# A change to a kernel

A Trainium2 kernel in raw Bass. Each change is traced through the code before it is run; then its result is given, and at the end why.

## The inputs

The reference program's inputs, by name, type and shape:

~~~text
x: float32 [8, 512, 512]
ctx_1024: float32 [8, 77, 512]
cond_1024: float32 [8, 512]
mask_BxS2_bf1: bool [8, 77]
mask_SxS_bk0: bool [512, 512]
L0_xcond_Wq: float32 [512, 512]
L0_xcond_bq: float32 [512]
L0_xcond_Wkv: float32 [512, 1024]
L0_xcond_bkv: float32 [1024]
L0_xcond_Wp: float32 [512, 512]
L0_xcond_bp: float32 [512]
L0_xcond_Wss_q: float32 [512, 1024]
L0_xcond_bss_q: float32 [1024]
L0_xcond_Wss_kv: float32 [512, 1024]
L0_xcond_bss_kv: float32 [1024]
L1_xcond_adaLN_W: float32 [512, 4608]
L1_xcond_adaLN_b: float32 [4608]
L1_xcond_norm1_w: float32 [512]
L1_xcond_qkv_W: float32 [512, 1536]
L1_xcond_attn_out_W: float32 [512, 512]
L1_xcond_normc_w: float32 [512]
L1_xcond_cq_W: float32 [512, 512]
L1_xcond_ck_W: float32 [512, 512]
L1_xcond_cv_W: float32 [512, 512]
L1_xcond_co_W: float32 [512, 512]
L1_xcond_norm2_w: float32 [512]
L1_xcond_mlp_W1: float32 [512, 2048]
L1_xcond_mlp_b1: float32 [2048]
L1_xcond_mlp_W2: float32 [2048, 512]
L1_xcond_mlp_b2: float32 [512]
~~~

## The kernel

This version passes the check below. Parts that the changes do not touch are left out, as marked.

~~~python
from contextlib import ExitStack
import numpy as np
import concourse.bass as bass
from concourse import mybir
F32 = mybir.dt.float32
F32R = mybir.dt.float32r
BF16 = mybir.dt.bfloat16
U8 = mybir.dt.uint8
ALU = mybir.AluOpType
ACT = mybir.ActivationFunctionType
AX_X = mybir.AxisListType.X
P = 128
B = 8
S = 512
D = 512
L = 77
NH = 16
HD = D // NH
KC = D // P
TT = S // P
HG = P // HD
NG = NH // HG
# ... lines 23 to 31 left out
STEPS = NG * TT
TURN_LAG = HG + 1
ATTEND_LAG = TURN_LAG + HG
# ... lines 35 to 48 left out
def wait_apart(eng, sem, value):
    eng.wait_ge(sem, value)
    eng.sem_inc(PASSED[eng.engine], 1)
# ... lines 52 to 64 left out
def prologue(nc, k):
    with ExitStack() as ctx:
# ... lines 67 to 120 left out
        def _(sp):
# ... lines 122 to 147 left out
            for layer in range(2):
                for m in range(KC):
                    for half in range(2):
                        sp.wait_ge(k_evac, n + 1)
                        sp.dma_start(k.keys[layer][4 * half:4 * half + 4, m].rearrange("b p t -> p b t"),
# ... lines 153 to 197 left out
        def _(dve):
# ... lines 199 to 233 left out
            for n in range(8, 16):
                c, half = (n - 8) // 2, n % 2
                out = ctx_t[:, 1, c, 4 * L * half:4 * L * half + 4 * L].rearrange("p (b t) -> p b t", b=4)
                bs = slice(4 * half, 4 * half + 4)
# ... lines 238 to 252 left out
        def _(pe):
# ... lines 254 to 276 left out
            for n in range(16):
                src = ctx_raw if n < 8 else ctx_nn
                c, half = n % 8 // 2, n % 2
# ... lines 280 to 288 left out
                for j in range(4):
                    last = pe.transpose(tp[n % 4][:, j * L:(j + 1) * L], src[:, 4 * half + j, c * P:(c + 1) * P], k.ident[0:L, 0:L])
# ... lines 291 to 294 left out
            for layer in range(2):
# ... lines 296 to 299 left out
                for i in range(8):
                    n, m, half = layer * 8 + i, i // 2, i % 2
                    if n >= 2:
                        pe.wait_ge(k_evac, n - 1)
                    for c in range(KC):
                        last = pe.matmul(acc[n % 2][:, 0:4 * L], wk[:, c, m * P:(m + 1) * P],
                                         ctx_t[:, 1 - layer, c, 4 * L * half:4 * L * half + 4 * L], start=c == 0, stop=c == KC - 1)
# ... lines 307 to 376 left out
        for n, (_, high, _, scale) in enumerate(chunks):
            act.wait_ge(self.chunk_in[n % 4], 16 * (n // 4 + 1))
            if scale != 1.0:
                act.mul(self.stage[:, n % 4, :], self.stage[:, n % 4, :], scale).then_inc(self.scaled, 1)
                act.wait_ge(self.scaled, 1 + sum(c[3] != 1.0 for c in chunks[:n]))
            act.copy(high, self.stage[:, n % 4, :]).then_inc(self.high_done, 1)
    def low(self, dve, chunks):
        for n, (_, high, low, _) in enumerate(chunks):
            dve.wait_ge(self.high_done, n + 1)
            dve.tensor_tensor(low, self.stage[:, n % 4, :], high.bitcast(F32), ALU.subtract).then_inc(self.low_done, 1)
def weight_chunks(w, cols, high, low, scale=1.0):
    return [(w[c * P:(c + 1) * P, cols], high[:, c, :], low[:, c, :], scale) for c in range(KC)]
class CrossCounts:
    def __init__(self, nc, ctx):
        def count(name, per, unit=1):
            return Count(nc, ctx, f"x_{name}", per, unit)
        self.norm = Norm(nc, ctx, "x")
        self.keys_in = count("keys_in", HG, 16)
        self.vals_in = count("vals_in", 1, 16)
        self.gate_in = count("gate_in", 1, 16)
        self.res_in = count("res_in", 1, 16)
        self.dense_mm = count("dense_mm", 8)
        self.dense_out = count("dense_out", 8)
        self.scored = count("scored", 16)
        self.masked = count("masked", 16)
        self.row_max = count("row_max", 16)
        self.shifted = count("shifted", 16)
        self.exped = count("exped", 16)
        self.summed = count("summed", 16)
        self.inverted = count("inverted", 16)
        self.probs = count("probs", 16)
        self.turned = count("turned", 16)
        self.turned_out = count("turned_out", 16)
        self.attended = count("attended", NG)
        self.att_high = count("att_high", NG)
        self.att_low = count("att_low", NG)
        self.projected = count("projected", TT)
        self.gated = count("gated", TT)
        self.added = count("added", TT)
        self.stored = Count(nc, ctx, "x_stored", 1, 16, base=0)
def cross_phase(nc, k, c, layer, src, dst):
    with ExitStack() as ctx:
        def sb(name, shape, dt=F32):
            return ctx.enter_context(nc.sbuf_tensor(f"x{layer}_" + name, shape, dt))
        def ps(name):
            return ctx.enter_context(nc.psum_tensor(f"x{layer}_ps_" + name, [P, 512], F32))
        off = layer * B
        nm = c.norm
        if layer == 0:
            wq, wo, mod, gate_op = "L0_xcond_Wq", "L0_xcond_Wp", k.mod[0], ALU.add
        else:
            wq, wo, mod, gate_op = "L1_xcond_cq_W", "L1_xcond_co_W", k.mod[2], ALU.mult
        bf = norm_buffers(sb)
        wqh, wql = sb("wqh", [P, KC, D], F32R), sb("wql", [P, KC, D], F32R)
        woh, wol = sb("woh", [P, KC, D], F32R), sb("wol", [P, KC, D], F32R)
        full = sb("full", [P, KC, S])
        xh, xl = sb("xh", [P, KC, S], F32R), sb("xl", [P, KC, S], F32R)
        queries = [sb(f"queries{n}", [P, NG, S]) for n in range(2)]
        keys = [sb(f"keys{n}", [P, NG, GL]) for n in range(2)]
        vals = sb("vals", [L, D])
        scores = sb("scores", [P, 4, GL])
        mx, sums, inv = sb("mx", [P, 2, HG]), sb("sums", [P, STEPS, HG]), sb("inv", [P, STEPS, HG])
        probs = sb("probs", [P, STEPS, GL])
        probs_t = [sb(f"probs_t{n}", [L, HG, S]) for n in range(2)]
        ah, al = [sb(f"ah{n}", [P, NG, S], F32R) for n in range(2)], [sb(f"al{n}", [P, NG, S], F32R) for n in range(2)]
        gate = sb("gate", [P, D])
        gated = sb("gated", [P, 2, D])
        res = sb("res", [P, TT, D])
        bq = sb("bq", [P, KC])
        mask = sb("mask", [P, L])
        if layer == 1:
            mask_u8, ctx_mask = sb("mask_u8", [P, B * L], U8), sb("ctx_mask", [P, B * L])
        dense, score_ps, turn_ps = [ps(f"dense{n}") for n in range(2)], [ps(f"score{n}") for n in range(2)], [ps(f"turn{n}") for n in range(2)]
        att_ps, out_ps = ps("att"), ps("out")
        wt = Weights(nc, ctx, f"x{layer}", res)
        bq_in, keys_zeroed, mask_done = (ctx.enter_context(nc.semaphore(f"x{layer}_{x}")) for x in ("bq_in", "keys_zeroed", "mask_done"))
        mask_in = bq_in
        chunks = weight_chunks(k.ins[wq], slice(0, D), wqh, wql) + weight_chunks(k.ins[wo], slice(0, D), woh, wol)
        def heads4(ap):
            return ap.rearrange("p (h t) -> p h t", h=HG)
# ... lines 457 to 463 stand in the diff
                    if n >= TURN_LAG:
                        turn(b, n - TURN_LAG)
                    elif before:
                        turn(b - 1, n - TURN_LAG + STEPS)
                    if after and n >= QUERY_AT:
                        query(b + 1, (n - QUERY_AT) // 2, (n - QUERY_AT) % 2, 1 - par)
                    g, rest = divmod(n - ATTEND_LAG, HG)
                    if rest == 0 and g >= 0:
# ... lines 472 to 477 stand in the diff
                        project(b - 1, (n - PROJECT_AT) // 2, (n - PROJECT_AT) % 2, 1 - par)
            for n in range(NORM_STAGES):
                norm(0, n)
            for m in range(NG):
                query(0, m, 0, 0)
                query(0, m, 1, 0)
            entry(0, 0, False, True)
            with eng.Fori(0, B // 2 - 1) as j:
                entry(j * 2 + 1, 1, True, True)
                entry(j * 2 + 2, 0, True, True)
            entry(B - 1, 1, True, False)
            for h in range(NH - TURN_LAG, NH):
# ... lines 490 to 501 stand in the diff
                sp.sem_inc(nm.x_in.sem, nm.x_in.credit)
                for q in (c.keys_in, c.vals_in, c.gate_in, c.res_in):
                    sp.sem_inc(q.sem, q.credit)
            def load_x(b):
                wait_apart(sp, c.dense_out.sem, c.dense_out.at(b + off, KC - 8))
                sp.dma_start(bf["x"][:, :, :], row(src, b)).then_inc(nm.x_in.sem, 16)
            def load_keys(b, par):
                wait_apart(sp, c.scored.sem, c.scored.at(b + off, HG - STEPS))
                for r in range(HG):
                    rows = slice(HD * r, HD * r + HD)
                    sp.dma_start(keys[par][rows, :, r * L:(r + 1) * L],
                                 k.keys[layer][bass.ds(b, 1)].rearrange("o g p t -> (o p) g t")[rows]
                                 ).then_inc(c.keys_in.sem, 16)
            def load_vals(b):
                wait_apart(sp, c.attended.sem, c.attended.at(b + off, 0))
                sp.dma_start(vals[:, :], k.vals[layer][bass.ds(b * L, L), :]).then_inc(c.vals_in.sem, 16)
            def load_res(b, first=False):
                if layer == 1:
                    wait_apart(sp, c.gated.sem, c.gated.at(b + off, 0))
                    sp.dma_start(gate[:, :], k.gates[1][bass.ds(b, 1), :].rearrange("o n -> (o n)").partition_broadcast(P)).then_inc(c.gate_in.sem, 16)
                if not (layer == 0 and first):
                    wait_apart(sp, c.stored.sem, c.stored.at(b + off, 0))
                sp.dma_start(res[:, :, :], row(src, b)).then_inc(c.res_in.sem, 16)
            load_x(0)
            wt.load(sp, chunks)
            if layer == 0:
                sp.dma_start(bq[:, :], k.ins["L0_xcond_bq"].rearrange("(c p) -> p c", p=P), allow_slow_non_contiguous=True).then_inc(bq_in, 16)
                sp.dma_start(gate[:, :], k.ins["L0_xcond_bp"].partition_broadcast(P)).then_inc(c.gate_in.sem, 16)
            else:
                sp.dma_start(mask_u8[:, :], k.ins["mask_BxS2_bf1"].rearrange("b s -> (b s)").partition_broadcast(P)).then_inc(mask_in, 16)
# ... lines 532 to 550 stand in the diff
                pool.memset(keys[n][:, :, :], 0.0).then_inc(keys_zeroed, 1)
            if layer == 0:
                for q in (nm.var_eps_done, nm.rstd_done, c.probs, c.added):
                    pool.sem_inc(q.sem, q.credit)
            def norm(b, i):
                if i == 1:
                    norm_rstd(pool, nm, bf, b + off, k.neg_half)
            def normalise(b, n):
                pool.wait_ge(c.inverted.sem, c.inverted.at(b + off, n + 1))
                pool.tensor_tensor(heads4(probs[:, n, :]), heads4(probs[:, n, :]), per_head(inv[:, n, :]), ALU.mult).then_inc(c.probs.sem, 1)
            def score(b, n, par):
                if n:
                    normalise(b, n - 1)
# ... lines 564 to 571 stand in the diff
                pool.tensor_tensor(res[:, t, :], res[:, t, :], gated[:, t % 2, :], ALU.add).then_inc(c.added.sem, 1)
# ... lines 573 to 579 stand in the diff
            if layer == 0:
                for q in (c.dense_out, nm.high, c.exped, c.turned_out, c.att_high):
                    act.sem_inc(q.sem, q.credit)
            wt.high(act, chunks)
            if layer == 0:
                act.wait_ge(bq_in, 16)
            def norm(b, i):
                n = b + off
                if i == NORM_TURN:
                    act.wait_ge(nm.mod_done.sem, nm.mod_done.at(n, 1))
                for ch in norm_chunks(i):
                    act.wait_ge(c.dense_mm.sem, c.dense_mm.at(n, ch + 1))
                    act.wait_ge(nm.low.sem, nm.low.at(n, ch + 1 - KC))
                    act.activation(full[:, ch, :], dense[ch % 2][:, :], ACT.Identity, bias=bf["mod"][:, 1, ch, :],
                                   scale=bf["mod"][:, 0, ch, :]).then_inc(c.dense_out.sem, 1)
# ... lines 595 to 602 stand in the diff
                else:
                    act.copy(queries[par][:, m, :], dense[m % 2][:, :]).then_inc(c.dense_out.sem, 1)
            def score(b, n, par):
                n0 = b + off
                if n % HG == 0:
                    act.wait_ge(c.turned.sem, c.turned.at(n0, n + HG - STEPS))
                act.wait_ge(c.shifted.sem, c.shifted.at(n0, n + 1))
                act.activation(probs[:, n, :], scores[:, n % 4, :], ACT.Exp, scale=SCALE).then_inc(c.exped.sem, 1)
            def turn(b, h):
                n0 = b + off
                if h % HG == 0:
# ... lines 614 to 623 stand in the diff
                for q in (nm.stats_done, nm.mean_var, nm.normed, nm.mod_done, nm.low, c.row_max, c.shifted, c.summed,
                          c.inverted, c.att_low, c.gated):
                    dve.sem_inc(q.sem, q.credit)
            else:
                dve.sem_inc(c.masked.sem, c.masked.credit)
            wt.low(dve, chunks)
            if layer == 1:
                dve.wait_ge(mask_in, 16)
                dve.tensor_scalar(ctx_mask[:, :], mask_u8[:, :], BIG, -BIG, ALU.mult, ALU.add).then_inc(mask_done, 1)
                dve.wait_ge(mask_done, 1)
            def norm(b, i):
                n = b + off
                if i < 2:
                    norm_stats(dve, nm, bf, n, (2 * i, 2 * i + 1))
                if i == 1:
                    mod_copy(dve, nm, bf, mod, b, n, c.dense_out, c.dense_out.at(n, KC - 8))
                if i == 2:
                    norm_apply(dve, nm, bf, n)
                for ch in norm_chunks(i):
                    dve.wait_ge(nm.high.sem, nm.high.at(n, ch + 1))
                    dve.tensor_tensor(xl[:, ch, :], full[:, ch, :], xh[:, ch, :].bitcast(F32), ALU.subtract).then_inc(nm.low.sem, 1)
            def invert(b, n):
                n0 = b + off
                dve.wait_ge(c.exped.sem, c.exped.at(n0, n + 1))
                dve.tensor_reduce(sums[:, n, :], heads4(probs[:, n, :]), AX_X, ALU.add).then_inc(c.summed.sem, 1)
                dve.wait_ge(c.summed.sem, c.summed.at(n0, n + 1))
                dve.wait_ge(c.probs.sem, c.probs.at(n0, n + 1 - STEPS))
                dve.reciprocal(inv[:, n, :], sums[:, n, :]).then_inc(c.inverted.sem, 1)
            def score(b, n, par):
                n0 = b + off
                if n == 0 and layer == 1:
                    dve.wait_ge(c.masked.sem, c.masked.at(b, 0))
                    dve.tensor_copy(mask[:, :], ctx_mask[:, bass.ds(b * L, L)]).then_inc(mask_done, 1)
                    dve.wait_ge(mask_done, b + 2)
                raw, out = heads4(score_ps[n % 2][:, 0:GL]), heads4(scores[:, n % 4, :])
                dve.wait_ge(c.scored.sem, c.scored.at(n0, n + 1))
                dve.wait_ge(c.exped.sem, c.exped.at(n0, n - 3))
                if layer == 1:
                    dve.tensor_tensor(out, raw, mask[:, :].unsqueeze(1).broadcast_to([P, HG, L]), ALU.add).then_inc(c.masked.sem, 1)
                    dve.wait_ge(c.masked.sem, c.masked.at(b, n + 1))
                    raw = out
                dve.tensor_reduce(mx[:, n % 2, :], raw, AX_X, ALU.max).then_inc(c.row_max.sem, 1)
                dve.wait_ge(c.row_max.sem, c.row_max.at(n0, n + 1))
                dve.tensor_tensor(out, raw, per_head(mx[:, n % 2, :]), ALU.subtract).then_inc(c.shifted.sem, 1)
                if n:
# ... lines 669 to 687 stand in the diff
                for q in (c.dense_mm, c.scored, c.turned, c.attended, c.projected):
                    pe.sem_inc(q.sem, q.credit)
            pe.wait_ge(wt.low_done, len(chunks))
            def norm(b, i):
                n = b + off
                if i == NORM_TURN:
                    pe.wait_ge(nm.normed.sem, nm.normed.at(n, TT))
                for ch in norm_chunks(i):
                    pe.wait_ge(c.dense_out.sem, c.dense_out.at(n, ch - 1))
                    for t in range(TT):
                        last = pe.transpose(dense[ch % 2][:, t * P:(t + 1) * P], bf["x"][:, t, ch * P:(ch + 1) * P], k.ident[:, :])
                    last.then_inc(c.dense_mm.sem, 1)
            def query(b, m, half, par):
                n = b + off
                if m == 0 and half == 0:
                    pe.wait_ge(nm.low.sem, nm.low.at(n, KC))
                if half == 0:
                    pe.wait_ge(c.dense_out.sem, c.dense_out.at(n, 4 + m - 1))
                last = split_matmul(pe, dense[m % 2][:, :], [(wqh[:, ch, m * P:(m + 1) * P], wql[:, ch, m * P:(m + 1) * P]) for ch in range(KC)],
                                    [(xh[:, ch, :], xl[:, ch, :]) for ch in range(KC)], half, 2)
                if half:
                    last.then_inc(c.dense_mm.sem, 1)
            def score(b, n, par):
                n0, g, t = b + off, n // HG, n % HG
                if n == 0:
                    pe.wait_ge(c.keys_in.sem, c.keys_in.at(n0, HG))
                if t == 0:
                    pe.wait_ge(c.dense_out.sem, c.dense_out.at(n0, 5 + g))
                freed, fn = (c.shifted, n0) if layer == 0 else (c.masked, b)
                pe.wait_ge(freed.sem, freed.at(fn, n - 1))
                pe.matmul(score_ps[n % 2][:, 0:GL], queries[par][:, g, t * P:(t + 1) * P], keys[par][:, g, :],
                          start=True, stop=True).then_inc(c.scored.sem, 1)
            def turn(b, h):
                n0, g, r = b + off, h // HG, h % HG
                if r == 0:
                    pe.wait_ge(c.probs.sem, c.probs.at(n0, 4 * g + 4))
                pe.wait_ge(c.turned_out.sem, c.turned_out.at(n0, h - 1))
                for t in range(TT):
                    last = pe.transpose(turn_ps[h % 2][0:L, t * P:(t + 1) * P], probs[:, 4 * g + t, r * L:(r + 1) * L], k.ident[:, :])
                last.then_inc(c.turned.sem, 1)
            def attend(b, g, par):
                n0 = b + off
                if g == 0:
                    pe.wait_ge(c.vals_in.sem, c.vals_in.at(n0, 1))
                pe.wait_ge(c.turned_out.sem, c.turned_out.at(n0, HG * g + HG))
                pe.wait_ge(c.att_low.sem, c.att_low.at(n0, g))
                for r in range(HG):
                    h = HG * g + r
                    last = pe.matmul(att_ps[HD * r:HD * r + HD, :], vals[:, h * HD:(h + 1) * HD], probs_t[g % 2][:, r, :],
                                     start=True, stop=True)
                last.then_inc(c.attended.sem, 1)
            def project(b, t, half, par):
                n0 = b + off
                if t == 0 and half == 0:
                    pe.wait_ge(c.att_low.sem, c.att_low.at(n0, NG))
                if half == 0:
                    pe.wait_ge(c.gated.sem, c.gated.at(n0, t))
                last = split_matmul(pe, out_ps[:, :], [(ah[par][:, ch, t * P:(t + 1) * P], al[par][:, ch, t * P:(t + 1) * P]) for ch in range(KC)],
# ... lines 746 to 752 stand in the diff
    with ExitStack() as ctx:
        def sb(name, shape, dt=F32):
            return ctx.enter_context(nc.sbuf_tensor("s_" + name, shape, dt))
        def ps(name):
            return ctx.enter_context(nc.psum_tensor("s_ps_" + name, [P, 512], F32))
        def count(name, per, unit=1, base=None):
            return Count(nc, ctx, "s_" + name, per, unit, base)
        mod = k.mod[1]
        nm = Norm(nc, ctx, "s")
        gate_in, res_in = count("gate_in", 1, 16), count("res_in", 1, 16)
        stored = count("stored", 1, 16, base=0)
        dense_mm = count("dense_mm", 16)
        act_dense = count("act_dense", 8)
        cos_done, shuffled = count("cos_done", 8), count("shuffled", 8)
        sin_done, roped = count("sin_done", 8), count("roped", 8)
        qk_high, qk_low = count("qk_high", 8), count("qk_low", 8)
        stack_in = [count(f"stack_in{w}", 12 * NG, 16) for w in range(2)]
        scored, masked, exped, inverted, probs_done = (count(x, 2 * HS) for x in ("scored", "masked", "exped", "inverted", "probs_done"))
        turned, turned_out = count("turned", 2 * HS), count("turned_out", 2 * HS)
        attended, att_out = count("attended", 2 * NG), count("att_out", 2 * NG)
        projected, gated_done, added = count("projected", TT), count("gated_done", TT), count("added", TT)
        mask_in, mask_done, rope_in, wo_in = (ctx.enter_context(nc.semaphore("s_" + x)) for x in ("mask_in", "mask_done", "rope_in", "wo_in"))
        bf = norm_buffers(sb)
        res = bf["x"]
        wh, wl = sb("wh", [P, KC, 3 * D], F32R), sb("wl", [P, KC, 3 * D], F32R)
        wo = sb("wo", [P, KC, D])
        full = sb("full", [P, 2, S])
        xh, xl = sb("xh", [P, KC, S], F32R), sb("xl", [P, KC, S], F32R)
        rope = sb("rope", [P, 2, S // 2])
        with_cos, swapped = sb("with_cos", [P, 2, S]), sb("swapped", [P, 2, S])
        parts = sb("parts", [P, 2, 2, S], F32R)
        stacks = [sb(f"stack{w}", [3 * HD, 2 * HG, S], F32R) for w in range(2)]
        vals = [sb(f"vals{n}", [P, TT, D]) for n in range(2)]
        mask_add = sb("mask_add", [P, TT, S], BF16)
        scores = sb("scores", [P, 2, S])
        low_score, sums, inv = sb("low_score", [P, PR]), sb("sums", [P, PR]), sb("inv", [P, PR])
        probs = sb("probs", [P, PR, S])
        probs_t = sb("probs_t", [P, HG, KC, S // 2])
        att = sb("att", [P, NG, S])
        gate, gated = sb("gate", [P, D]), sb("gated", [P, 2, D])
        mask_u8 = gated[:, 0, :].bitcast(U8).rearrange("p (t n) -> p t n", t=TT)
        dense, score_ps, turn_ps = [ps(f"dense{n}") for n in range(2)], [ps(f"score{n}") for n in range(2)], [ps(f"turn{n}") for n in range(2)]
        att_ps, out_ps = ps("att"), ps("out")
        wt = Weights(nc, ctx, "s", probs)
        w_qkv = k.ins["L1_xcond_qkv_W"]
        chunks = [(w_qkv[c * P:(c + 1) * P, j * D:(j + 1) * D], wh[:, c, j * D:(j + 1) * D], wl[:, c, j * D:(j + 1) * D],
                   -SCALE if j == 0 else 1.0) for j in range(3) for c in range(KC)]
        def schedule(eng, lag, head, tail, norm_in, norm_out, qk, value, project):
            def entry(b, par, before, after):
                for s in range(HS):
                    head(b, s)
                    if s >= lag:
                        tail(b, s - lag, par)
                    elif before:
                        tail(b - 1, s - lag + HS, 1 - par)
                    if s in (0, 1, 9, 11, 17, 19):
                        qk(b, s // 8 + 1, s // 2 % 2 if s > 1 and s != 9 and s != 17 else 0 if s != 1 else 1)
                    if before and s in (3, 4, 5):
                        for t in {3: (0, 1), 4: (2,), 5: (3,)}[s]:
                            project(b - 1, t)
                    if after and s == 16:
                        norm_in(b + 1)
                    if after and s == 20:
                        norm_out(b + 1)
                    if after and s in (25, 26):
                        qk(b + 1, 0, s - 25)
                    if after and 27 <= s <= 30:
                        value(b + 1, s - 27, 1 - par)
            norm_in(0)
            norm_out(0)
            qk(0, 0, 0)
            qk(0, 0, 1)
            for t in range(TT):
                value(0, t, 0)
            entry(0, 0, False, True)
            with eng.Fori(0, B // 2 - 1) as j:
                entry(j * 2 + 1, 1, True, True)
                entry(j * 2 + 2, 0, True, True)
            entry(B - 1, 1, True, False)
            for s in range(HS - lag, HS):
                tail(B - 1, s, 1)
            for t in range(TT):
                project(B - 1, t)
        def nothing(*_):
            pass
        def dense_slot(kind, i, w=0):
            return {"norm": i, "qk": 4 + w if i == 0 else 8 + 2 * i + w, "value": 6 + i}[kind]
        block = ctx.enter_context(nc.Block())
        @block.sync
        def _(sp):
            for q in (nm.x_in, gate_in, res_in, *stack_in):
                sp.sem_inc(q.sem, q.credit)
            def load_x(b):
                sp.dma_start(bf["x"][:, :, :], row(src, b)).then_inc(nm.x_in.sem, 16)
            def load_res(b):
                wait_apart(sp, gated_done.sem, gated_done.at(b, 0))
                sp.dma_start(gate[:, :], k.gates[0][bass.ds(b, 1), :].rearrange("o n -> (o n)").partition_broadcast(P)).then_inc(gate_in.sem, 16)
                sp.dma_start(res[:, :, :], row(src, b)).then_inc(res_in.sem, 16)
# ... lines 851 to 859 left out
            def entry(b, first, last):
# ... lines 861 to 865 left out
                if last:
                    load_res(b)
                else:
                    load_x(b + 1)
                stack(b, 2)
                stack(b, 3)
                if not last:
                    wait_apart(sp, act_dense.sem, act_dense.at(b + 1, KC))
                    load_res(b)
                    stack(b + 1, 0)
            load_x(0)
# ... lines 877 to 882 left out
            with sp.Fori(1, B - 1) as b:
# ... lines 884 to 886 left out
        def _(pool):
# ... lines 888 to 901 left out
            def tail(b, s, par):
# ... lines 903 to 906 left out
            def project(b, t):
# ... lines 908 to 914 left out
            schedule(pool, 1, nothing, tail, norm_in, nothing, qk, nothing, project)
            pool.wait_ge(stored.sem, stored.at(B - 1, 1))
        @block.scalar
        def _(act):
# ... lines 919 to 921 left out
            def norm_out(b):
                act.wait_ge(nm.mod_done.sem, nm.mod_done.at(b, 1))
                for ch in range(KC):
                    act.wait_ge(dense_mm.sem, dense_mm.at(b, dense_slot("norm", ch) + 1))
# ... lines 926 to 928 left out
            def value(b, t, par):
                u = dense_slot("value", t)
                act.wait_ge(dense_mm.sem, dense_mm.at(b, u + 1))
                act.copy(vals[par][:, t, :], dense[u % 2][:, :]).then_inc(act_dense.sem, 1)
# ... lines 933 to 939 left out
            def tail(b, s, par):
# ... lines 941 to 945 left out
                if r == HG - 1:
                    act.wait_ge(attended.sem, attended.at(b, slot + 1))
                    half = slot % 2 * (S // 2)
                    act.copy(att[:, slot // 2, half:half + S // 2], att_ps[:, 0:S // 2]).then_inc(att_out.sem, 1)
            schedule(act, LAG, head, tail, nothing, norm_out, nothing, value, nothing)
        @block.vector
        def _(dve):
# ... lines 953 to 989 left out
            def head(b, s):
                half = s // HG % 2
                for n in (2 * s, 2 * s + 1):
                    dve.wait_ge(scored.sem, scored.at(b, n + 1))
                    wait_apart(dve, exped.sem, exped.at(b, n - 1))
                    dve.tensor_tensor_reduce(scores[:, n % 2, :], score_ps[n % 2][:, :], mask_add[:, 2 * half + n % 2, :], 1.0, BIG,
                                             ALU.add, ALU.min, low_score[:, n % PR:n % PR + 1]).then_inc(masked.sem, 1)
            def tail(b, s, par):
# ... lines 998 to 1001 left out
            def project(b, t):
# ... lines 1003 to 1007 left out
            schedule(dve, 1, head, tail, norm_in, norm_out, qk_both, nothing, project)
        @block.tensor
        def _(pe):
# ... lines 1011 to 1014 left out
            def dense_free(b, u):
# ... lines 1016 to 1018 left out
                elif 6 <= prev < 10:
                    pe.wait_ge(act_dense.sem, act_dense.at(b, prev - 1))
                elif prev < 0:
# ... lines 1022 to 1037 left out
            def value(b, t, par):
# ... lines 1039 to 1042 left out
            def head(b, s):
                g, half, r = s // (2 * HG), s // HG % 2, s % HG
# ... lines 1045 to 1047 left out
                for n in (2 * s, 2 * s + 1):
                    pe.wait_ge(masked.sem, masked.at(b, n - 1))
                    t, slot = 2 * half + n % 2, g % 2 * HG + r
                    pe.matmul(score_ps[n % 2][:, :], stacks[0][:, slot, t * P:(t + 1) * P], stacks[1][:, slot, :],
                              start=True, stop=True).then_inc(scored.sem, 1)
            def tail(b, s, par):
# ... lines 1054 to 1062 left out
                if r == HG - 1:
# ... lines 1064 to 1067 left out
                    for ch in range(KC):
                        for h in range(HG):
                            last = pe.matmul(att_ps[HD * h:HD * h + HD, 0:S // 2], vals[par][:, ch, (HG * g + h) * HD:(HG * g + h + 1) * HD],
                                             probs_t[:, h, ch, :], start=ch == 0, stop=ch == KC - 1)
                    last.then_inc(attended.sem, 1)
            def project(b, t):
                pe.wait_ge(att_out.sem, att_out.at(b, 2 * NG))
# ... lines 1075 to 1078 left out
            schedule(pe, LAG, head, tail, nothing, norm_out, qk, value, project)
def mlp_phase(nc, k, src, dst):
    with ExitStack() as ctx:
# ... lines 1082 to 1105 left out
        hid_ps, norm_ps, out_ps = [ps(f"hid{n}") for n in range(2)], [ps(f"norm{n}") for n in range(2)], [ps(f"out{n}") for n in range(TT)]
# ... lines 1107 to 1111 left out
        def schedule(eng, norm_in, norm_t_, norm_split, up, down, finish):
            def entry(b, after):
                for f in range(NF):
                    up(b, f)
                    if f >= mlag:
                        down(b, f - mlag)
                    if after and f == 6:
                        norm_in(b + 1)
                    if after and f == 10:
                        norm_t_(b + 1)
                if after:
                    norm_split(b + 1)
                for f in range(NF - mlag, NF):
                    down(b, f)
                finish(b)
            norm_in(0)
            norm_t_(0)
            norm_split(0)
            with eng.Fori(0, B - 1) as b:
                entry(b, True)
            entry(B - 1, False)
        def nothing(*_):
# ... lines 1134 to 1136 left out
        def _(sp):
            for q in (nm.x_in, gate_in, res_in):
                sp.sem_inc(q.sem, q.credit)
            def load_x(b):
                wait_apart(sp, full_done.sem, full_done.at(b, 0))
                sp.dma_start(bf["x"][:, :, :], row(src, b)).then_inc(nm.x_in.sem, 16)
            def load_res(b, first=False):
                wait_apart(sp, gated_done.sem, gated_done.at(b, 0))
                sp.dma_start(gate[:, :], k.gates[2][bass.ds(b, 1), :].rearrange("o n -> (o n)").partition_broadcast(P)).then_inc(gate_in.sem, 16)
                if not first:
                    wait_apart(sp, stored.sem, stored.at(b, 0))
                sp.dma_start(res[:, :, :], row(src, b)).then_inc(res_in.sem, 16)
            load_x(0)
# ... lines 1150 to 1153 left out
            load_res(0, first=True)
            load_x(1)
            with sp.Fori(1, B - 1) as b:
                load_res(b)
                load_x(b + 1)
            load_res(B - 1)
        @block.gpsimd
        def _(pool):
# ... lines 1162 to 1170 left out
            schedule(pool, lambda b: norm_rstd(pool, nm, bf, b, k.neg_half), nothing, nothing, nothing, nothing, finish)
            pool.wait_ge(stored.sem, stored.at(B - 1, 1))
        @block.scalar
        def _(act):
# ... lines 1175 to 1189 left out
            schedule(act, nothing, norm_t_, nothing, up, nothing, nothing)
        @block.vector
        def _(dve):
# ... lines 1193 to 1221 left out
            schedule(dve, norm_in, nothing, norm_split, up, nothing, finish)
        @block.tensor
        def _(pe):
# ... lines 1225 to 1249 left out
            schedule(pe, nothing, norm_t_, nothing, up, down, nothing)
# ... lines 1251 to 1257 left out
def program(nc, ins, rope, out):
    with ExitStack() as ctx:
# ... lines 1260 to 1263 left out
        k.keys = nc.dram_tensor("ctx_keys", (2, B, NG, P, L), F32).ap()
# ... lines 1265 to 1294 left out
~~~

## The check

Each version is built for the chip and then run in the instruction-level simulator with its race detector on. The run must end, and the outputs must be finite and agree with the reference within bounds. A version can fail by a data race, a semaphore race, a deadlock, NaN or inf, wrong values, a read of memory that it has not written, or a refusal by the build. The simulator fills memory that was never written with NaN and refuses most reads of bytes that still belong to an earlier tile.

## Change 1, to the kernel above

~~~diff
--- before.py
+++ after.py
@@ -457,7 +457,7 @@
         def per_head(ap):
             return ap.unsqueeze(2).broadcast_to([P, HG, L])
         block = ctx.enter_context(nc.Block())
-        def schedule(eng, score, turn, query, attend, norm, project):
+        def schedule(eng, score, turn, query, attend, attend_out, norm, project):
             def entry(b, par, before, after):
                 for n in range(STEPS):
                     score(b, n, par)
@@ -472,6 +472,10 @@
                         attend(b, g, par)
                     elif rest == 0 and before:
                         attend(b - 1, g + NG, 1 - par)
+                    elif rest == 1 and g >= 0:
+                        attend_out(b, g, par)
+                    elif rest == 1 and before:
+                        attend_out(b - 1, g + NG, 1 - par)
                     if after and n < NORM_STAGES:
                         norm(b + 1, n)
                     if before and 0 <= n - PROJECT_AT < 2 * TT:
@@ -490,12 +494,16 @@
                 turn(B - 1, h)
                 if h % HG == ATTEND_LAG % HG:
                     attend(B - 1, h // HG - 1, 1)
+                    attend_out(B - 1, h // HG - 1, 1)
             attend(B - 1, NG - 1, 1)
+            attend_out(B - 1, NG - 1, 1)
             for t in range(TT):
                 project(B - 1, t, 0, 1)
                 project(B - 1, t, 1, 1)
         def nothing(*_):
             pass
+        def evacuated(m, half):
+            return ([m - 1] if half == 0 and m else []) + ([m] if half and m == KC - 1 else [])
         @block.sync
         def _(sp):
             if layer == 0:
@@ -532,19 +540,25 @@
             sp.wait_ge(keys_zeroed, 2)
             load_keys(0, 0)
             load_vals(0)
+            load_keys(1, 1)
             load_x(1)
+            load_x(2)
             sp.wait_ge(wt.low_done, len(chunks))
             load_res(0, first=True)
-            load_keys(1, 1)
-            with sp.Fori(0, B // 2 - 1) as j:
+            load_keys(2, 0)
+            with sp.Fori(0, B // 2 - 2) as j:
                 for i in range(2):
-                    b = j * 2 + 1 + i
-                    load_x(b + 1)
-                    load_keys(b + 1, i)
-                    load_vals(b)
-                    load_res(b)
-            load_vals(B - 1)
-            load_res(B - 1)
+                    load_x(j * 2 + 3 + i)
+                    load_vals(j * 2 + 1 + i)
+                    load_res(j * 2 + 1 + i)
+                    load_keys(j * 2 + 3 + i, 1 - i)
+            load_x(B - 1)
+            load_vals(B - 3)
+            load_res(B - 3)
+            load_keys(B - 1, 1)
+            for b in (B - 2, B - 1):
+                load_vals(b)
+                load_res(b)
         @block.gpsimd
         def _(pool):
             for n in range(2):
@@ -564,8 +578,9 @@
                 if n == STEPS - 1:
                     normalise(b, n)
             def project(b, t, half, par):
-                if half == 0:
-                    return
+                for u in evacuated(t, half):
+                    project_out(b, u)
+            def project_out(b, t):
                 if t == 0:
                     pool.wait_ge(c.res_in.sem, c.res_in.at(b + off, 1))
                 pool.wait_ge(c.gated.sem, c.gated.at(b + off, t + 1))
@@ -573,7 +588,7 @@
                 if t == TT - 1:
                     pool.wait_ge(c.added.sem, c.added.at(b + off, TT))
                     pool.dma_start(row(dst, b), res[:, :, :]).then_inc(c.stored.sem, 16)
-            schedule(pool, score, nothing, nothing, nothing, norm, project)
+            schedule(pool, score, nothing, nothing, nothing, nothing, norm, project)
             pool.wait_ge(c.stored.sem, c.stored.at(B - 1 + off, 1))
         @block.scalar
         def _(act):
@@ -595,8 +610,9 @@
                     act.wait_ge(c.dense_out.sem, c.dense_out.at(n, ch + 1))
                     act.copy(xh[:, ch, :], full[:, ch, :]).then_inc(nm.high.sem, 1)
             def query(b, m, half, par):
-                if half == 0:
-                    return
+                for u in evacuated(m, half):
+                    query_out(b, u, par)
+            def query_out(b, m, par):
                 act.wait_ge(c.dense_mm.sem, c.dense_mm.at(b + off, 5 + m))
                 if layer == 0:
                     act.activation(queries[par][:, m, :], dense[m % 2][:, :], ACT.Identity, bias=bq[:, m:m + 1]).then_inc(c.dense_out.sem, 1)
@@ -614,10 +630,10 @@
                     act.wait_ge(c.attended.sem, c.attended.at(n0, h // HG - 1))
                 act.wait_ge(c.turned.sem, c.turned.at(n0, h + 1))
                 act.copy(probs_t[h // HG % 2][:, h % HG, :], turn_ps[h % 2][0:L, :]).then_inc(c.turned_out.sem, 1)
-            def attend(b, g, par):
+            def attend_out(b, g, par):
                 act.wait_ge(c.attended.sem, c.attended.at(b + off, g + 1))
                 act.copy(ah[par][:, g, :], att_ps[:, :]).then_inc(c.att_high.sem, 1)
-            schedule(act, score, turn, query, attend, norm, nothing)
+            schedule(act, score, turn, query, nothing, attend_out, norm, nothing)
         @block.vector
         def _(dve):
             if layer == 0:
@@ -669,19 +685,20 @@
                     invert(b, n - 1)
                 if n == STEPS - 1:
                     invert(b, n)
-            def attend(b, g, par):
+            def attend_out(b, g, par):
                 dve.wait_ge(c.att_high.sem, c.att_high.at(b + off, g + 1))
                 dve.tensor_tensor(al[par][:, g, :], att_ps[:, :], ah[par][:, g, :].bitcast(F32), ALU.subtract).then_inc(c.att_low.sem, 1)
             def project(b, t, half, par):
+                for u in evacuated(t, half):
+                    project_out(b, u)
+            def project_out(b, t):
                 n0 = b + off
-                if half == 0:
-                    return
                 if t == 0:
                     dve.wait_ge(c.gate_in.sem, c.gate_in.at(0, 1) if layer == 0 else c.gate_in.at(b + 1, 1))
                 dve.wait_ge(c.projected.sem, c.projected.at(n0, t + 1))
                 dve.wait_ge(c.added.sem, c.added.at(n0, t - 1))
                 dve.tensor_tensor(gated[:, t % 2, :], out_ps[:, :], gate[:, :], gate_op).then_inc(c.gated.sem, 1)
-            schedule(dve, score, nothing, nothing, attend, norm, project)
+            schedule(dve, score, nothing, nothing, nothing, attend_out, norm, project)
         @block.tensor
         def _(pe):
             if layer == 0:
@@ -746,7 +763,7 @@
                                     [(woh[:, ch, :], wol[:, ch, :]) for ch in range(KC)], half, 2)
                 if half:
                     last.then_inc(c.projected.sem, 1)
-            schedule(pe, score, turn, query, attend, norm, project)
+            schedule(pe, score, turn, query, attend, nothing, norm, project)
 HS = NG * 2 * HG
 ROT = [(d + HD // 2) % HD for d in range(HD)]
 def self_phase(nc, k, src, dst):
~~~

### Trace

1. The diff, in order.
 - `schedule` gains `attend_out`, called where `rest == 1`. It touches att_ps, att_high, att_low, ah and al.
 - The tail calls `attend_out` after each `attend`.
 - `evacuated(m, half)` is new.
 - The sync queue's loads are reordered: `load_keys(1, 1)` moves ahead of `load_x(1)`, `load_x(2)` and `load_keys(2, 0)` are added before the loop, and the loop now runs B // 2 - 2 times with other indices. It touches keys, bf["x"], vals, res, gate and their DMA semaphores.
 - Pool's project becomes `project_out`, one half-step later (res, gated, added).
 - ACT's query becomes `query_out`, one half-step later (dense, queries, dense_out). ACT's attend becomes `attend_out`.
 - DVE's attend and project get the same treatment (att_ps, al, out_ps, gated).
 - PE passes `nothing` for `attend_out`.

2. Constants: KC = TT = NG = HG = 4, STEPS = 16, TURN_LAG = 5, ATTEND_LAG = 9, B = 8. QUERY_AT, PROJECT_AT and NORM_STAGES are in left-out lines.

3. `attend_out` placement. n = 9 gives (0, 0), so PE attends g = 0. n = 10 gives (0, 1), so ACT and DVE evacuate it. n = 13 and 14 do g = 1. n = 1 and 2 give g = -2, which is b-1, g = 2. n = 5 and 6 give b-1, g = 3. Can PE overwrite att_ps early? PE's `attend` waits `c.att_low.at(n0, g)`, so g = 1 at n = 13 needs the low part of g = 0, produced at n = 10. ACT's turn(b, 5) at n = 10 comes before `attend_out` and needs only PE's turn 5, which waits `turned_out` 4. No cycle here. In the tail, h = 13 does attend 2 and its evacuation, and attend 3 follows h = 15. PE waits `att_low` 3 there, which has been produced.

4. Project. PE's project(t = 0, half 0) waits `c.att_low.at(n0, NG)`, now produced at DVE step 6 instead of step 5. If PROJECT_AT were 5, PE would block ahead of score(6), and DVE's score(6) would block ahead of `attend_out`. The value is in a left-out line, so this place stays open and carries little weight.

5. `evacuated`: (0,0) gives [], (0,1) gives [], (1,0) gives [0], (2,0) gives [1], (3,0) gives [2], (3,1) gives [3]. Each index appears once. PE's project(1, 0) waits `gated` 1, which DVE makes in the same step after its score. That needs `projected` 1 from PE's earlier half-step. Pool's `project_out(t)` waits `gated` t+1, and DVE waits `added` t-1, which is older.

6. Queries. PE's query(m, 0) waits `dense_out` 4 + m - 1. For m = 3 that is 6, meaning `query_out(0)` and `query_out(1)`. ACT did `query_out(1)` at (2,0), an earlier half-step, so the wait can be met. `query_out(3)` stays at (3,1), ahead of the next entry, whose score at g = 3 waits `dense_out` 8.

7. The sync queue at the start, new order: `load_x(0)`, weights, `load_keys(0, 0)`, `load_vals(0)`, `load_keys(1, 1)`, `load_x(1)`, `load_x(2)`. The first line of `load_keys` is `wait_apart(sp, c.scored.sem, c.scored.at(b + off, HG - STEPS))`, and `wait_apart` is a `wait_ge` on the issuing queue. For b = 1 the value is at(1, 4 - 16) = at(1, -12). With `count("scored", 16)` that equals at(0, 4), the fourth score matmul of batch 0. DVE's own wait, `c.scored.at(n0, n + 1)` for n = 3, names the same value and confirms the meaning. `load_x(1)` is therefore not issued until PE has done score(0, 3).

8. Can PE reach score(0, 3) without x of batch 1? PE's score has `pe.wait_ge(freed.sem, freed.at(fn, n - 1))`. For n = 0 and 1 the value is at or below the starting credit. For n = 2 it is 1, and for n = 3 it is 2. In layer 0 `freed` is `shifted`, incremented at the end of DVE's score(n). So score(0, 3) needs DVE's score(0, 0) and score(0, 1).

9. What stands between those two on DVE? `entry(0, 0, False, True)` at n = 0 runs `score(0, 0)`, then `if after and n < NORM_STAGES: norm(b + 1, n)`. NORM_STAGES exceeds 0 because `norm(0, n)` runs over range(NORM_STAGES) and DVE uses stages 0 to 2 at least. DVE's norm(1, 0) calls `norm_stats(dve, nm, bf, n, (0, 1))`, the statistics of bf["x"] for batch 1. The body of `norm_stats` is left out, but bf["x"] is filled only by `load_x`, signalled on `nm.x_in`. Statistics of batch 1 can be right only after that load, so DVE must wait there for `x_in` of batch 1.

10. Could `load_x(1)` be issued elsewhere or earlier? The only loads before it are `load_x(0)`, the weights, the layer's small loads, keys and values of batch 0, and `load_keys(1, 1)`. No other queue loads bf["x"] in this phase. PE's own order adds nothing: PE may go as far as score(0, 2), giving scored = 3 above credit, then stops at `shifted` 2 if nothing stopped it sooner.

11. The cycle:
 - sync waits for scored 4 before issuing x(1);
 - PE's fourth score waits for shifted 2;
 - DVE's second score stands behind norm(1, 0);
 - norm(1, 0) waits for x(1).
 The old order issued `load_x(1)` before `load_keys(1, 1)`, and its wait `dense_out.at(1, -4)` = at(0, 4) is met by norm(0) in the prologue. In layer 1 `freed` is `masked`, also incremented inside DVE's score(0, 1), so the shape is the same.

12. Remaining loads, briefly. `load_x(2)` waits for the four norm evacuations of batch 1, after x(1) was consumed, so those two DMAs do not overlap on one semaphore. The loop j = 0..1 covers x 3 to 6, vals and res 1 to 4, keys 3 to 6 with parities 1, 0. After it come x(7), vals and res 5, keys 7 on parity 1, then vals and res 6 and 7. Counts are complete: keys 0 to 7, x 0 to 7, vals and res 0 to 7.

13. Weighing. The cycle of step 11 depends on no timing: every edge is a queue order or a wait, and it is met in the first entry of the first cross phase, before any output. The possible PROJECT_AT trouble of step 4 would come later and is also a hang. The forecast is a deadlock, with sync parked on `c.scored` in `load_keys(1, 1)`.

Verdict before the run: it deadlocks (chance of passing: 4 in 100).

### Result

The version deadlocked.

~~~text
DeadlockException: Deadlock detected!
simulate(): machine quiescent with 15 timeline(s) still parked — deadlock:
  Core 0: DVE waits for SP, SP waits for PE, PE waits for DVE.
  The program has branches, so an instruction said to be still to come may never run.
  Core 0: DVE is stuck at I-2022 (BNStats, kernel.py:340): x_x_in (Sem146) is 32 and must be >= 48. SP I-797 (DMACopy, kernel.py:515) would add 16, but comes 6 instructions after I-790, where SP is stuck; 10 more instructions would add to it.
  Core 0: SP is stuck at I-790 (EventSemaphore, just before kernel.py:520): x_scored (Sem161) is 19 and must be >= 20. PE I-3145 (Matmult, kernel.py:735) would add 1, but PE is stuck at it; 124 more instructions w
~~~

## Trying a fix

Step 11 names this cycle. `x_x_in` 32 against 48 is `norm(1, 0)` lacking x(1). `x_scored` 19 against 20 is SP's wait in `load_keys(1, 1)`, issued before `load_x(1)`. The message is cut in PE's part. Only x(1) must come first.

~~~diff
--- before.py
+++ after.py
@@ -541,6 +541,6 @@
             load_keys(0, 0)
             load_vals(0)
+            load_x(1)
             load_keys(1, 1)
-            load_x(1)
             load_x(2)
             sp.wait_ge(wt.low_done, len(chunks))
~~~

`load_x(1)` waits only for batch 0's norm evacuations, so DVE can reach its second score and PE its fourth. Keys 1 and x(2) are both needed only in entry 1. Later loads keep x(b) ahead of keys b, and vals of a batch are wanted at n = 9, likely after the next norm. The hidden risk is `PROJECT_AT`: at 5 it would deadlock through the delayed `attend_out`. Its value is not printed, but 6 to 8 would work. Chance of passing: 84 in 100.

The patched version passed the check.

The run confirms that both cross phases end with agreeing outputs; the patched version was not run on a chip. The swap cures the fault and adds no wait. It gives up only the place of `load_keys(1, 1)` ahead of `load_x(1)`; that load still precedes `load_x(2)` and `load_res(0, first=True)`. Later printed loads already put x(b) before keys b. That 6 to 8 would work for `PROJECT_AT` is a guess at a left-out line; the pass rules out a hang there.

## Why change 1 failed

The deciding rule comes from the code and the message: a queue does not pass a wait it is parked at, and here each missing increment stands behind such a wait. The Trainium skill's page "Debugging Trainium Hangs" lists unsatisfiable semaphore waits as a cause of hangs. Before the change `load_x(1)` stood ahead of `load_keys(1, 1)`, and that order protected these lines. A chip would hang too (not run).

The trace in hindsight. The forecast was right. Steps 7 to 11 decided it, and they hold. The message prints the DVE and SP waits with their values and PE as stuck at its Matmult; that PE waits for `shifted` 2 comes from the code. Step 9 rested on the left-out body of `norm_stats`; the BNStats wait in the message confirms it. Step 4 left open whether PROJECT_AT is 5, which would block PE before DVE's evacuation. The patched version keeps that schedule and ends, so that hang does not occur; the value itself stays unprinted.

To carry over. When loads on one issuing queue are reordered, list the wait at the head of each load, and check that meeting it does not need data from a load now placed behind it, following the consumers' program order through the prefetch stages.
